# A change to a kernel

A Trainium2 kernel in raw Bass. Each change is traced through the code before it is run; then its result is given, and at the end why.

## The inputs

From the reference program:

~~~python
kernel_name = 'mk_seq_preln_d1_jaxref_r4_f6ece6'
~~~

The reference program's inputs, by name, type and shape:

~~~text
L0_attn_x: float32 [2, 2048, 256]
L0_attn_W1q: float32 [256, 256]
L0_attn_b1q: float32 [256]
L0_attn_W2q: float32 [256, 256]
L0_attn_b2q: float32 [256]
L0_attn_W1k: float32 [256, 256]
L0_attn_b1k: float32 [256]
L0_attn_W2k: float32 [256, 256]
L0_attn_b2k: float32 [256]
L0_attn_W1v: float32 [256, 256]
L0_attn_b1v: float32 [256]
L0_attn_W2v: float32 [256, 256]
L0_attn_b2v: float32 [256]
L0_attn_ln_w: float32 [256]
L0_attn_ln_b: float32 [256]
L0_ffn_tile_sigs: float32 [8, 32]
L0_ffn_W: float32 [8, 256, 256]
L0_ffn_b: float32 [8, 256]
~~~

## The kernel

This version passes the check below. Parts that the changes do not touch are left out, as marked.

~~~python
from contextlib import ExitStack
import concourse.bass as bass
from concourse import mybir
F32 = mybir.dt.float32
F32R = mybir.dt.float32r
I32 = mybir.dt.int32
ALU = mybir.AluOpType
ACT = mybir.ActivationFunctionType
AX_X = mybir.AxisListType.X
P = 128
NB = 2
T = 2048
C = 256
KC = C // P
GT = 512
CH = GT // P
PER = T // GT
STEPS = NB * PER
LAST = STEPS - 1
NT = 8
DP = 32
LOW = 32
EPS = 1e-5
# ... lines 24 to 30 stand in the diff
FILLS = 16
WARM = 24
SPLIT = ((0, 0), (0, 1), (1, 0))
Q, K, V = range(3)
SPLITS = PER * CH - 1
ROUTED = 25
def mk_seq_kernel(nc, x, w1, w2, bias_cols, rows3, sigs2, ffn_w, ffn_b, pe, out):
    sorted_rows = nc.dram_tensor("sorted_rows", [SLOTS * P, ROW], F32, kind="Internal").ap()
    slot_rows = sorted_rows.rearrange("(n p) d -> n p d", p=P)
    x_gbp = x.rearrange("b (g c p) d -> b g p c d", p=P, c=CH)
    out_rows = out.rearrange("b s d -> (b s) d")
    with ExitStack() as ctx:
        def sb(name, shape, dt=F32):
            return ctx.enter_context(nc.sbuf_tensor(name, shape, dt))
        def ps(name):
            return ctx.enter_context(nc.psum_tensor(name, [P, 512], F32))
        def sem(name):
# ... lines 48 to 54 stand in the diff
        row_stage = sb("row_stage", [P, 3, C])
        lnw_row, lnb_row, b2v_row = [row_stage[:, i] for i in range(3)]
        warm = sb("warm", [P, 1])
        ident = sb("ident", [P, P])
        tril = sb("tril", [P, P])
        half = sb("half", [P, CH])
        xt = [sb(f"xt{i}", [P, CH, C]) for i in range(2)]
        xres = [sb(f"xres{i}", [P, CH, ROW]) for i in range(2)]
        xn = sb("xn", [P, CH, C])
# ... lines 64 to 70 left out
        k32 = sb("k32", [P, KC, GT])
        v32 = sb("v32", [P, CH, C])
        sc32 = sb("sc32", [P, GT])
        xnT = sb("xnT", [P, 2, KC, GT], F32R)
        qT = sb("qT", [P, 2, KC, GT], F32R)
        kT = sb("kT", [P, 2, KC, GT], F32R)
# ... lines 77 to 79 left out
        state = sb("state", [P, 2, KC * C], F32R)
        cen = sb("cen", [P, CH, C])
        st2 = sb("st2", [P, CH, 6])
        mv2 = sb("mv2", [P, CH, 2])
        ve2 = sb("ve2", [P, CH])
        rs2 = sb("rs2", [P, CH])
        st3 = sb("st3", [P, CH, 6])
        mv3 = sb("mv3", [P, CH, 2])
        ve3 = sb("ve3", [P, CH])
        nm3 = sb("nm3", [P, CH])
# ... lines 90 to 93 left out
        w_ps = ps("w_ps")
# ... lines 95 to 125 left out
        k_hi = sem("k_hi")
        k_lo = sem("k_lo")
# ... lines 128 to 143 left out
        var2 = sem("var2")
        rstd2 = sem("rstd2")
        x1_made = sem("x1_made")
        stat3 = sem("stat3")
        aggr3 = sem("aggr3")
        var3 = sem("var3")
        rstd3 = sem("rstd3")
        shift3 = sem("shift3")
        row_out = [sem(f"row_out{i}") for i in range(2)]
        sgn = sb("sgn", [2 * DP, 2, NT])
        sgn_r = sb("sgn_r", [2 * DP, NT], F32R)
        sig_in = sb("sig_in", [2 * DP, NT])
        bias_raw = [sb(f"bias_raw{i}", [LOW + 1, C]) for i in range(2)]
        bias_hl = sb("bias_hl", [P, NT * C], F32R)
        ones_r = sb("ones_r", [P, P], F32R)
        blank = sb("blank", [P, ROW])
# ... lines 160 to 162 left out
        def carve(*dims):
# ... lines 164 to 167 left out
            assert carved[0] <= 4 * KC * C
# ... lines 169 to 171 left out
        rsc = carve(NT, NJ)
        req = carve(NT, NJ)
        rcand = carve(NT, NJ)
        onehot = carve(NT, NJ)
        ranks = carve(2, NT, NJ)
        incl = carve(NT, NJ)
        before = carve(NT, NJ)
        place = carve(NT, NJ)
        slot_t = carve(NT, NJ)
        blk_gt = carve(NT, NJ)
        past = carve(NSLOT, NT)
# ... lines 183 to 187 left out
        revt = sb("revt", [P, NT, NJ])
        keep = sb("keep", [P, NT, NJ])
        blk_edge = sb("blk_edge", [P, NT, NJ])
        slot_no = sb("slot_no", [P, NSLOT, NT])
        keep8 = sb("keep8", [P, NT])
        sums8 = sb("sums8", [P, 3, NT])
        nblk, ends, starts = [sums8[:, i] for i in range(3)]
        tile_f = sb("tile_f", [P, NSLOT])
        tile_i = sb("tile_i", [1, NSLOT], I32)
# ... lines 197 to 202 left out
        H_ROWS = 6 * GT // ROW
        T_ROWS = 12 * GT // ROW
        ALL_ROWS = H_ROWS + T_ROWS
        REUSED = SLOTS - ALL_ROWS
        in_hT = sb("slot_rows", [P, T_ROWS, ROW])
        def row_buf(n):
            i = n % ALL_ROWS
            if i < H_ROWS:
                return in_h32[:, i * ROW:i * ROW + ROW]
# ... lines 212 to 218 left out
        def y_bank(n):
            return [ring[2], w_ps][n % 2] if n < NSLOT else [o_ps[0], ring[2], o_ps[1], w_ps][n % 4]
# ... lines 221 to 226 left out
        rv = sem("rv")
        rp = sem("rp")
        wf_t = sem("wf_t")
        wf_hi = sem("wf_hi")
        wf_lo = sem("wf_lo")
# ... lines 232 to 240 left out
        y_ps = sem("y_ps")
# ... lines 242 to 247 left out
        def cols(c):
            return slice(c * P, (c + 1) * P)
# ... lines 250 to 256 left out
        def _(sp):
# ... lines 258 to 278 left out
            for s in range(LAST):
# ... lines 280 to 283 left out
                if s + 2 < NT:
# ... lines 285 to 295 left out
            sp.wait_ge(fill, FILLS * LAST + 14)
            for n in range(H_ROWS, NSLOT):
# ... lines 298 to 300 left out
            for n in range(NSLOT, SLOTS):
# ... lines 302 to 305 left out
        def _(te):
            def mm3(o, lhs, rhs, start=True, stop=True, check=False):
                n = len(lhs)
                for k in range(n):
                    for i, (a, c) in enumerate(SPLIT):
                        last = te.matmul(o, lhs[k][a], rhs[k][c], start=start and k == 0 and i == 0,
                                         stop=stop and k == n - 1 and i == 2, skip_group_check=check)
                return last
            def wpair(m, k, n0, n1):
                return [w_sp[:, m, a, k, n0:n1] for a in range(2)]
            def front_transposes(s, first):
                te.wait_ge(xn_done, s + 1)
                for k in range(KC):
                    if not first:
                        te.wait_ge(v_sum if k else ktok_lo, 2 * s)
# ... lines 321 to 328 stand in the diff
                        te.wait_ge(w_lo, m // 2 + 1)
                    for k in range(KC):
                        if m == 0:
                            te.wait_ge(xnT_lo, 2 * s + 1 + k)
                        last = mm3(ring[(2 + m) % 3][:, :], [wpair(m // 2, k, m % 2 * P, m % 2 * P + P)],
                                   [[xnT[:, a, k, :] for a in range(2)]], start=k == 0, stop=k == KC - 1)
                    last.then_inc(fill, 1)
            def front_qk(s, which, first):
                te.wait_ge(h_lo_dve, 3 * s + which + 1)
# ... lines 338 to 340 left out
                for j in (2 * which, 2 * which + 1):
# ... lines 342 to 345 left out
                    mm3(ring[(8 + j) % 3][:, :], [wpair(3 + which, k, j % 2 * P, j % 2 * P + P) for k in range(KC)],
                        [[hT[:, 2 * which + k, a, :] for a in range(2)] for k in range(KC)]).then_inc(fill, 1)
            def front_v(s, first):
# ... lines 349 to 352 left out
                for j in range(2):
# ... lines 354 to 357 left out
                    for c in (2 * j, 2 * j + 1):
                        last = mm3(ring[j][:, c % 2 * C:c % 2 * C + C],
                                   [[hT[:, 4 + k, a, cols(c)] for a in range(2)] for k in range(KC)],
                                   [wpair(5, k, 0, C) for k in range(KC)])
                    last.then_inc(fill, 1)
            def front_scores(s):
                te.wait_ge(q_lo, 2 * s + 2)
                te.wait_ge(k_lo, 2 * s + 2)
                if s:
                    te.wait_ge(sc_mask, s)
                for c in range(CH):
                    last = mm3(sc_ps[:, cols(c)], [[kT[:, a, k, cols(c)] for a in range(2)] for k in range(KC)],
                               [[qT[:, a, k, cols(c)] for a in range(2)] for k in range(KC)])
                last.then_inc(scores, 1)
            def front_ktok(s):
                for n in range(2):
# ... lines 374 to 377 left out
                    for i in range(4):
                        last = te.transpose(ring[(14 + n) % 3][:, cols(i)], k32[:, i % 2, cols(2 * n + i // 2)],
                                            ident[:, :])
                    last.then_inc(fill, 1)
            def back_chunk(s, c):
                i = CH * s + c
                if i >= 2:
                    te.wait_ge(o_cen, i - 1)
                o = o_ps[c % 2][:, 0:C]
                seen = has_state(s, c)
                if seen:
                    te.wait_ge(s_lo, splits_before(s, c))
                    mm3(o, [[qT[:, a, k, cols(c)] for a in range(2)] for k in range(KC)],
                        [[state[:, a, k * C:k * C + C] for a in range(2)] for k in range(KC)], stop=False)
                if c == 0:
                    te.wait_ge(v_lo, 2 * s + 2)
                    te.wait_ge(ktok_lo, 2 * s + 2)
                vs = [vtok[:, a, c, :] for a in range(2)]
                if not seen:
                    te.wait_ge(zeroed, s // PER + 1)
                if state_kept(s, c):
                    for k in range(KC):
                        last = mm3(s_ps[:, k * C:k * C + C], [[ktok[:, a, c, cols(k)] for a in range(2)]], [vs],
                                   start=False, check=True)
                    last.then_inc(s_ready, 1)
                if c == 0:
                    te.wait_ge(sc_lo, s + 1)
                mm3(o, [[scT[:, a, cols(c)] for a in range(2)]], [vs], start=not seen).then_inc(o_ready, 1)
# ... lines 406 to 412 stand in the diff
                                            tile_stage[t % 2][:, o, cols(k)], ident[:, :])
                last.then_inc(wf_t, 1)
            def route_scores():
                te.wait_ge(rv, 3)
                te.wait_ge(table_in, 16)
                for j in range(NJ):
                    last = te.matmul(sc_ps[:, j * NT:j * NT + NT], peT[:, cols(j)], sgn_r[:, :],
                                     start=True, stop=True)
                last.then_inc(rp, 1)
            def route_counts():
                te.wait_ge(rv, 9)
# ... lines 424 to 435 left out
            front_qk(0, 1, True)
            front_v(0, True)
            front_ktok(0)
            te.wait_ge(rv, 10)
            front_scores(0)
            for s in range(LAST):
                front_transposes(s + 1, False)
                back_chunk(s, 0)
# ... lines 444 to 459 stand in the diff
                if n >= 3:
                    te.wait_ge(xb_lo, n - 2)
                elif n == 0:
                    te.wait_ge(ktok_lo, 2 * STEPS)
                elif n == 1:
                    te.wait_ge(v_sum, 2 * STEPS)
                else:
                    te.wait_ge(sc_mask, STEPS)
                for k in range(KC):
# ... lines 469 to 483 stand in the diff
                        slot_transposes(n + 2)
# ... lines 485 to 498 stand in the diff
        def _(act):
            act.dma_start(sig_in[:, :], sigs2).then_inc(sigs_in, 16)
            act.dma_start(b_cols[:, :, :].rearrange("p a k -> p (a k)"), bias_cols).then_inc(small_in, 16)
            act.dma_start(row_stage[:, :, :], rows3.partition_broadcast(P)).then_inc(small_in, 16)
            act.wait_ge(consts, 3)
            nc.scalar.activation(warm[:, :], half[:, 0:1], ACT.Gelu)
            def xnT_rounded(s):
                for k in range(KC):
                    act.wait_ge(fill, FILLS * s + 1 + k)
                    nc.scalar.copy(xnT[:, 0, k, :], ring[k][:, :]).then_inc(xnT_hi, 1)
            def hidden(s, m):
# ... lines 510 to 513 left out
                nc.scalar.copy(hT[:, m, 0, :], h32[:, m, :]).then_inc(h_hi, 1)
# ... lines 515 to 520 left out
            def k_rounded(s):
                for j in range(2):
                    act.wait_ge(fill, FILLS * s + 11 + j)
                    nc.scalar.activation(k32[:, j, :], ring[(10 + j) % 3][:, :], ACT.Identity,
                                         bias=b2c[:, K, j:j + 1]).then_inc(k_full, 1)
                    act.wait_ge(k_full, 2 * s + 1 + j)
                    nc.scalar.copy(kT[:, 0, j, :], k32[:, j, :]).then_inc(k_hi, 1)
            def v_rounded(s):
                for j in range(2):
                    act.wait_ge(v_sum, 2 * s + 1 + j)
                    nc.scalar.copy(vtok[:, 0, 2 * j:2 * j + 2, :], v32[:, 2 * j:2 * j + 2, :]).then_inc(v_hi, 1)
            def scores_rounded(s):
                act.wait_ge(sc_mask, s + 1)
                nc.scalar.copy(scT[:, 0, :], sc32[:, :]).then_inc(sc_hi, 1)
            def ktok_rounded(s):
                for n in range(2):
                    act.wait_ge(fill, FILLS * s + 15 + n)
                    nc.scalar.copy(ktok[:, 0, 2 * n:2 * n + 2, :],
                                   ring[(14 + n) % 3][:, :].rearrange("p (c d) -> p c d", c=2)
                                   ).then_inc(ktok_hi, 1)
            def state_rounded(s, c):
                if state_kept(s, c):
                    act.wait_ge(s_ready, splits_before(s, c) + 1)
                    nc.scalar.copy(state[:, 0, :], s_ps[:, :]).then_inc(s_hi, 1)
            def lead_norm(s, cs):
                if cs[0] == 0:
                    act.wait_ge(shift1, s + 1)
                    act.wait_ge(fill, FILLS * (s - 1) + 2)
                for c in cs:
                    last = nc.scalar.activation(xn[:, c, :], xt[s % 2][:, c, :], ACT.Identity, bias=sh1[:, c:c + 1],
                                                scale=rs1[:, c:c + 1])
                if cs[-1] == CH - 1:
# ... lines 553 to 559 stand in the diff
            for i in range(6):
                if i < 3:
                    act.wait_ge(w_in[i], 16)
                else:
                    act.wait_ge(w_scaled, 1)
                    act.wait_ge(w_in[i], 16)
                nc.scalar.copy(w_sp[:, i, 0, :, :], w_stage[:, i, :, :]).then_inc(w_hi, 1)
                if i == 2:
# ... lines 568 to 573 left out
            act.dma_start(sorted_rows.rearrange("(n p) d -> p n d", p=P),
                          blank[:, :].unsqueeze(1).broadcast_to([P, SLOTS, ROW])).then_inc(blank_in, 16)
# ... lines 576 to 580 left out
            def slot_norm(n):
# ... lines 582 to 584 left out
                else:
                    act.wait_ge(fill, FILLS * LAST + 2)
                r = row_buf(n)
                nc.scalar.activation(xn[:, n % CH, :], r[:, 0:C], ACT.Identity, bias=r[:, SHIFT:SHIFT + 1],
                                     scale=r[:, RSTD:RSTD + 1]).then_inc(xnb_done, 1)
            def slot_rounded(n):
                act.wait_ge(xb_t, n + 1)
                if n == 0:
                    act.wait_ge(fill, FILLS * LAST + 8)
                nc.scalar.copy(xb_all[:, n % XB, 0, :], t_bank(n)[:, 0:C]).then_inc(xb_hi, 1)
            for s in range(LAST):
                xnT_rounded(s + 1)
                state_rounded(s, 0)
                hidden(s + 1, 0)
                hidden(s + 1, 1)
                state_rounded(s, 1)
# ... lines 601 to 611 stand in the diff
                q_rounded(s + 1)
                k_rounded(s + 1)
# ... lines 614 to 620 stand in the diff
            def slots(ns):
                for n in ns:
                    if n + 3 < SLOTS:
                        slot_norm(n + 3)
                    if n + 2 < SLOTS:
                        slot_rounded(n + 2)
# ... lines 627 to 638 stand in the diff
                dve.wait_ge(x_in[s % 2], 16 * (s // 2 + 1))
                for c in range(CH):
                    nc.vector.bn_stats(st1[:, c, :], xt[s % 2][:, c, :]).then_inc(stat1, 1)
            def lead_var(s):
                dve.wait_ge(stat1, CH * s + CH)
                alone(dve, gate_dve)
                for c in range(CH):
                    last = nc.vector.bn_aggr(mv1[:, c, :], st1[:, c, :])
                last.then_inc(aggr1, 1)
# ... lines 648 to 650 left out
                nc.vector.tensor_scalar(nm1[:, :], mv1[:, :, 0], -1.0, None, ALU.mult)
                nc.vector.tensor_scalar(ve1[:, :], mv1[:, :, 1], EPS, None, ALU.add).then_inc(var1, 1)
            def lead_norm(s):
# ... lines 654 to 656 left out
                for c in range(CH):
                    last = nc.vector.tensor_scalar(xn[:, c, :], xt[s % 2][:, c, :], mv1[:, c, 0:1], rs1[:, c:c + 1],
                                                   ALU.subtract, ALU.mult)
                last.then_inc(xn_done, 1)
            def xnT_rest(s):
                for k in range(KC):
                    dve.wait_ge(xnT_hi, 2 * s + 1 + k)
                    nc.vector.tensor_tensor(xnT[:, 1, k, :], ring[k][:, :], xnT[:, 0, k, :].bitcast(F32),
                                            ALU.subtract).then_inc(xnT_lo, 1)
            def h_rest(s, m):
                dve.wait_ge(h_hi, 6 * s + m + 1)
                nc.vector.tensor_tensor(hT[:, m, 1, :], h32[:, m, :], hT[:, m, 0, :].bitcast(F32),
                                        ALU.subtract).then_inc(h_lo_dve, 1)
            def q_rest(s):
                for j in range(2):
                    dve.wait_ge(q_hi, 2 * s + 1 + j)
# ... lines 673 to 683 stand in the diff
                    nc.vector.tensor_tensor(ktok[:, 1, 2 * n:2 * n + 2, :],
                                            ring[(14 + n) % 3][:, :].rearrange("p (c d) -> p c d", c=2),
                                            ktok[:, 0, 2 * n:2 * n + 2, :].bitcast(F32),
                                            ALU.subtract).then_inc(ktok_lo, 1)
            def v_biased(s, j):
                dve.wait_ge(fill, FILLS * s + 13 + j)
                nc.vector.tensor_tensor(v32[:, 2 * j:2 * j + 2, :], ring[j][:, :].rearrange("p (c d) -> p c d", c=2),
                                        b2v_row[:, :].unsqueeze(1).broadcast_to([P, 2, C]),
                                        ALU.add).then_inc(v_sum, 1)
            def scores_masked(s):
                dve.wait_ge(scores, s + 1)
                nc.vector.tensor_tensor(sc32[:, :].rearrange("p (c i) -> p c i", c=CH),
                                        sc_ps[:, :].rearrange("p (c i) -> p c i", c=CH),
                                        tril[:, :].unsqueeze(1).broadcast_to([P, CH, P]), ALU.mult).then_inc(sc_mask, 1)
            def scores_rest(s):
                dve.wait_ge(sc_hi, s + 1)
                nc.vector.tensor_tensor(scT[:, 1, :], sc32[:, :], scT[:, 0, :].bitcast(F32),
                                        ALU.subtract).then_inc(sc_lo, 1)
            def state_cleared():
                nc.vector.memset(s_ps[:, :], 0.0).then_inc(zeroed, 1)
            def state_rest(s, c):
                if state_kept(s, c):
                    dve.wait_ge(s_hi, splits_before(s, c) + 1)
                    nc.vector.tensor_tensor(state[:, 1, :], s_ps[:, :], state[:, 0, :].bitcast(F32),
                                            ALU.subtract).then_inc(s_lo, 1)
                    if s == PER - 1 and c == CH - 2:
                        dve.wait_ge(s_lo, SPLITS)
                        state_cleared()
            def out_centred(s, c):
                i = CH * s + c
                o = o_ps[c % 2][:, 0:C]
                dve.wait_ge(o_ready, i + 1)
                nc.vector.bn_stats(st2[:, c, :], o).then_inc(o_stat, 1)
                dve.wait_ge(o_stat, i + 1)
                alone(dve, gate_dve)
                nc.vector.bn_aggr(mv2[:, c, :], st2[:, c, :]).then_inc(o_aggr, 1)
# ... lines 720 to 754 stand in the diff
                                        ALU.subtract).then_inc(bias_lo, 1)
            done = [0]
            def link(ins):
                done[0] += 1
                ins.then_inc(rv, 1)
                dve.wait_ge(rv, done[0])
            def over_t(a):
                return a.unsqueeze(1).broadcast_to([P, NT, NJ])
            def over_j(a):
                return a.unsqueeze(2).broadcast_to([P, NT, NJ])
            def by_j(a):
                return a.rearrange("p t j -> p j t")
            def route_signs():
# ... lines 768 to 770 left out
                link(nc.vector.tensor_tensor(sgn_r[:, :], sgn[:, 0, :], sgn[:, 1, :], ALU.subtract))
            def route_argmax():
                dve.wait_ge(rp, 1)
                dve.wait_ge(rconst, 7)
                link(nc.vector.tensor_copy(rsc[:, :, :], sc_ps[:, 0:NJ * NT].rearrange("p (j t) -> p t j", t=NT)))
                link(nc.vector.tensor_reduce(rmax[:, :], by_j(rsc[:, :, :]), AX_X, ALU.max))
                link(nc.vector.tensor_tensor(req[:, :, :], rsc[:, :, :], over_t(rmax[:, :]), ALU.is_ge))
                link(nc.vector.tensor_tensor(rcand[:, :, :], req[:, :, :], revt[:, :, :], ALU.mult))
# ... lines 779 to 783 left out
            def route_blocks():
                link(nc.vector.tensor_tensor_scan(incl[:, :, :].rearrange("p t j -> p (t j)"),
                                                  keep[:, :, :].rearrange("p t j -> p (t j)"),
                                                  ranks[:, 1].rearrange("p t j -> p (t j)"), 0.0,
                                                  ALU.mult, ALU.add))
                link(nc.vector.tensor_tensor(blk_gt[:, :, :], over_j(incl[:, :, NJ - 1]), blk_edge[:, :, :],
                                             ALU.is_gt))
                link(nc.vector.tensor_reduce(nblk, blk_gt[:, :, :], AX_X, ALU.add))
                link(nc.vector.tensor_tensor_scan(ends, keep8[:, :], nblk, 0.0, ALU.mult, ALU.add))
                link(nc.vector.tensor_tensor(starts, ends, nblk, ALU.subtract))
            def route_slots():
                link(nc.vector.tensor_tensor(before[:, :, :], incl[:, :, :], ranks[:, 1], ALU.subtract))
                link(nc.vector.tensor_tensor(before[:, :, :], before[:, :, :], ranks[:, 0], ALU.add))
                link(nc.vector.scalar_tensor_tensor(out=place[:, :, :], in0=over_j(starts), scalar=float(P),
                                                    in1=before[:, :, :], op0=ALU.mult, op1=ALU.add))
                link(nc.vector.tensor_tensor(slot_t[:, :, :], place[:, :, :], onehot[:, :, :], ALU.mult))
                link(nc.vector.tensor_reduce(slot[:, :], by_j(slot_t[:, :, :]), AX_X, ALU.add))
            def route_tables():
                link(nc.vector.tensor_copy(slot_i[:, 0], slot[:, :]))
                link(nc.vector.tensor_scalar(slot_i[:, 1], slot[:, :], float(NSLOT * P), None, ALU.add))
                link(nc.vector.tensor_tensor(past[:, :, :], slot_no[:, :, :],
                                             ends.unsqueeze(1).broadcast_to([P, NSLOT, NT]), ALU.is_ge))
                link(nc.vector.tensor_reduce(tile_f[:, :], past[:, :, :], AX_X, ALU.add))
                link(nc.vector.tensor_scalar(tile_i[:, :], tile_f[0:1, :], float(NT - 1), None, ALU.min))
# ... lines 808 to 812 left out
            def weights_rest(ws):
                for i in ws:
                    dve.wait_ge(w_hi, i + 1)
                    nc.vector.tensor_tensor(w_sp[:, i, 1, :, :], w_stage[:, i, :, :],
                                            w_sp[:, i, 0, :, :].bitcast(F32), ALU.subtract).then_inc(w_lo, 1)
# ... lines 818 to 821 left out
            nc.vector.tensor_scalar(w_stage[:, 3, :, :], w_stage[:, 3, :, :], INV_SCALE, None,
                                    ALU.mult).then_inc(w_scaled, 1)
            weights_rest((3, 4, 5))
            dve.wait_ge(small_in, 32)
            nc.vector.tensor_scalar(b2c[:, Q, :], b2c[:, Q, :], INV_SCALE, None, ALU.mult).then_inc(w_scaled, 1)
            lead_stat(1)
            lead_var(1)
            h_rest(0, 0)
            route_argmax()
            for m in (2, 4):
                h_rest(0, m)
            route_ranks()
# ... lines 834 to 840 stand in the diff
            dve.wait_ge(consts, 4)
            scores_masked(0)
            scores_rest(0)
            xnT_rest(1)
            state_rest(0, 0)
            out_centred(0, 0)
            def slot_rest(n):
                dve.wait_ge(xb_hi, n + 1)
                nc.vector.tensor_tensor(xb_all[:, n % XB, 1, :], t_bank(n)[:, 0:C],
                                        xb_all[:, n % XB, 0, :].bitcast(F32), ALU.subtract).then_inc(xb_lo, 1)
            def slot_out(n):
                dve.wait_ge(y_ps, n + 1)
                r = row_buf(n)[:, 0:C]
                nc.vector.tensor_tensor(r, y_bank(n)[:, 0:C], r, ALU.add).then_inc(y_done, 1)
            def slots(ns):
                for n in ns:
                    if n + 2 < SLOTS:
                        slot_rest(n + 2)
                    slot_out(n)
            for s in range(LAST):
                state_rest(s, 1)
                out_centred(s, 1)
                if s == 0:
                    route_blocks()
                if s + 2 < STEPS:
                    lead_stat(s + 2)
                    lead_var(s + 2)
# ... lines 868 to 924 stand in the diff
            nc.gpsimd.memset(ident[:, :], 0.0).then_inc(consts, 1)
            pool.wait_ge(consts, 1)
# ... lines 927 to 932 stand in the diff
            def rstd_lead(s):
                pool.wait_ge(var1, s + 1)
                nc.gpsimd.tensor_tensor(rs1[:, :], ve1[:, :], half[:, :], ALU.pow).then_inc(rstd1, 1)
                pool.wait_ge(rstd1, s + 1)
                nc.gpsimd.tensor_tensor(sh1[:, :], nm1[:, :], rs1[:, :], ALU.mult).then_inc(shift1, 1)
            def residual(s):
                pool.wait_ge(x_in[s % 2], 16 * (s // 2 + 1))
                if s >= 2:
                    pool.wait_ge(row_out[s % 2], 64 * (s // 2))
                nc.gpsimd.iota(xres[s % 2][:, :, PLACE].bitcast(I32), [[P, CH]], base=s * GT, channel_multiplier=1)
                nc.gpsimd.tensor_tensor(xres[s % 2][:, :, 0:C], xt[s % 2][:, :, :],
                                        lnb_row[:, :].unsqueeze(1).broadcast_to([P, CH, C]),
                                        ALU.add).then_inc(res_done, 1)
            def h_rest(s, m):
                pool.wait_ge(h_hi, 6 * s + m + 1)
                nc.gpsimd.tensor_tensor(hT[:, m, 1, :], h32[:, m, :], hT[:, m, 0, :].bitcast(F32),
                                        ALU.subtract).then_inc(h_lo_pool, 1)
            def v_rest(s):
                for j in range(2):
                    pool.wait_ge(v_hi, 2 * s + 1 + j)
# ... lines 953 to 970 stand in the diff
                                            in_=xres[s % 2][:, c, :], in_offset=None).then_inc(row_out[s % 2], 16)
            pool.wait_ge(consts, 3)
            rstd_lead(0)
            nc.gpsimd.affine_select(out=tril[:, :], in_=tril[:, :], compare_op=ALU.is_ge, fill=0.0, base=0,
                                    pattern=[[1, P]], channel_multiplier=-1).then_inc(consts, 1)
            nc.gpsimd.memset(ones[:, :], 1.0).then_inc(rconst, 1)
            nc.gpsimd.memset(keep8[:, :], 1.0)
            nc.gpsimd.memset(keep[:, :, :], 1.0).then_inc(rconst, 1)
# ... lines 979 to 982 left out
            nc.gpsimd.iota(revt[:, :, :], [[-1, NT], [0, NJ]], base=NT, channel_multiplier=0, **exact)
            nc.gpsimd.iota(blk_edge[:, :, :], [[0, NT], [P, NJ]], base=0, channel_multiplier=0, **exact
                           ).then_inc(rconst, 1)
            nc.gpsimd.iota(slot_no[:, :, :], [[1, NSLOT], [0, NT]], base=0, channel_multiplier=0, **exact
# ... lines 987 to 991 left out
            nc.gpsimd.memset(blank[:, PLACE:PLACE + 1].bitcast(I32), NOWHERE).then_inc(blank_set, 1)
# ... lines 993 to 1003 left out
            for s in range(LAST):
                if s == 1:
                    pool.wait_ge(blank_in, 16)
                    pool.wait_ge(rv, ROUTED)
                if s:
                    rstd_x1(s - 1)
                    rows_sorted(s - 1, (0, 1))
# ... lines 1011 to 1013 left out
                if s:
                    rows_sorted(s - 1, (2, 3))
                h_rest(s + 1, 3)
                h_rest(s + 1, 5)
                rstd_out(s)
                residual(s + 1)
                v_rest(s + 1)
            def slots(ns):
                for n in ns:
                    pool.wait_ge(y_done, n + 1)
                    pool.indirect_dma_start(out=out_rows,
                                            out_offset=bass.IndirectOffsetOnAxis(
# ... lines 1026 to 1044 stand in the diff
    import math
    import numpy as np
    pos = np.arange(seq, dtype=np.float32)[:, None]
    step = np.arange(0, dim, 2, dtype=np.float32) * np.float32(-math.log(10000.0) / dim)
    angle = (pos * np.exp(step.astype(np.float64)).astype(np.float32)).astype(np.float64)
    table = np.zeros((seq, dim), dtype=np.float32)
    table[:, 0::2] = np.sin(angle)
    table[:, 1::2] = np.cos(angle)
    bits = np.ascontiguousarray(table.T).view(np.uint32)
# ... lines 1054 to 1058 left out
def kernel(**inputs):
# ... lines 1060 to 1065 left out
    col = lambda name: x[name].reshape(KC, P).T
# ... lines 1067 to 1084 left out
~~~

## The check

Each version is built for the chip and then run in the instruction-level simulator with its race detector on. The run must end, and the outputs must be finite and agree with the reference within bounds. A version can fail by a data race, a semaphore race, a deadlock, NaN or inf, wrong values, a read of memory that it has not written, or a refusal by the build. The simulator fills memory that was never written with NaN and refuses most reads of bytes that still belong to an earlier tile.

## Change 1, to the kernel above

~~~diff
--- before.py
+++ after.py
@@ -24,7 +24,7 @@
 INV_SCALE = float((C * 512) ** -0.5)
 NJ = T // P
 SHIFT, RSTD, PLACE = C, C + 1, C + 2
-ROW = C + 3
+ROW = C + 4
 NSLOT = NJ + NT - 1
 SLOTS = NB * NSLOT
 NOWHERE = 2 * NB * T
@@ -48,7 +48,7 @@
             return ctx.enter_context(nc.semaphore(name))
         w_stage = sb("w_stage", [P, 6, KC, C])
         w_sp = sb("w_sp", [P, 6, 2, KC, C], F32R)
-        wf = sb("wf", [P, NT, 2, KC * C], F32R)
+        wf = [[sb(f"wf{a}{k}", [P, NT * C], F32R) for k in range(KC)] for a in range(2)]
         b_cols = sb("b_cols", [P, 5, KC])
         b1c = b_cols[:, 0:3]
         b2c = b_cols[:, 3:5]
@@ -321,8 +321,17 @@
                     for c in range(CH):
                         last = te.transpose(ring[k][:, cols(c)], xn[:, c, cols(k)], ident[:, :])
                     last.then_inc(fill, 1)
+            tiles = []
+            def tile_number():
+                n = len(tiles)
+                if n < NSLOT:
+                    if n == 0:
+                        te.wait_ge(rv, ROUTED)
+                    tiles.append(te.value_load(tile_i[0:1, n:n + 1], min_val=0, max_val=NT - 1))
             def front_h(s, ms, first):
                 for m in ms:
+                    if 3 <= s < 7:
+                        tile_number()
                     if m >= 3:
                         te.wait_ge(gelu, 6 * s + m - 2)
                     if first and m % 2 == 0:
@@ -406,7 +415,7 @@
             def tile_weights(t):
                 te.wait_ge(tile_in[t % 2], 16 * (t // 2) + 16)
                 if t:
-                    te.wait_ge(wf_lo, t)
+                    te.wait_ge(wf_lo, KC * t)
                 for k in range(KC):
                     for o in range(KC):
                         last = te.transpose(w_ps[:, k * C + o * P:k * C + o * P + P],
@@ -444,16 +453,16 @@
                 front_h(s + 1, (0, 1), False)
                 back_chunk(s, 1)
                 front_h(s + 1, (2, 3), False)
-                tile_weights(s)
+                tile_weights(s + 1 if s else 0)
                 back_chunk(s, 2)
                 front_h(s + 1, (4, 5), False)
+                if s == 0:
+                    tile_weights(1)
                 back_chunk(s, 3)
                 front_qk(s + 1, 0, False)
                 front_qk(s + 1, 1, False)
                 front_v(s + 1, False)
                 front_ktok(s + 1)
-                if s + 1 == LAST:
-                    tile_weights(NT - 1)
                 front_scores(s + 1)
             def slot_transposes(n):
                 te.wait_ge(xnb_done, n + 1)
@@ -469,15 +478,15 @@
                     last = te.transpose(t_bank(n)[:, cols(k)], xn[:, n % CH, cols(k)], ident[:, :])
                 last.then_inc(xb_t, 1)
             def slot_products(n):
-                t = te.value_load(tile_i[0:1, n % NSLOT:n % NSLOT + 1], min_val=0, max_val=NT - 1)
+                t = tiles[n % NSLOT]
                 y = y_bank(n)[:, 0:C]
                 te.wait_ge(xb_lo, n + 1)
                 if y_before(n) is not None:
                     te.wait_ge(y_done, y_before(n) + 1)
                 te.matmul(y, ones_r[:, :], bias_hl[:, bass.ds(t * C, C)], start=True, stop=False)
                 mm3(y, [[xb_all[:, n % XB, a, cols(k)] for a in range(2)] for k in range(KC)],
-                    [[wf[:, bass.ds(t, 1), a, k * C:k * C + C].rearrange("p t c -> p (t c)") for a in range(2)]
-                     for k in range(KC)], start=False).then_inc(y_ps, 1)
+                    [[wf[a][k][:, bass.ds(t * C, C)] for a in range(2)] for k in range(KC)], start=False
+                    ).then_inc(y_ps, 1)
             def slots(ns):
                 for n in ns:
                     if n + 2 < SLOTS:
@@ -485,14 +494,12 @@
                     slot_products(n)
             slot_transposes(0)
             slot_transposes(1)
-            back_chunk(LAST, 0)
-            te.wait_ge(rv, ROUTED)
-            te.wait_ge(wf_lo, NT)
+            te.wait_ge(wf_lo, KC * NT)
             te.wait_ge(bias_lo, NT)
-            for c in range(1, CH):
-                slots((2 * c - 2, 2 * c - 1))
+            for c in range(CH):
+                slots((2 * c, 2 * c + 1))
                 back_chunk(LAST, c)
-            slots(range(2 * CH - 2, NSLOT))
+            slots(range(2 * CH, NSLOT))
             te.wait_ge(o_cen, CH * STEPS)
             slots(range(NSLOT, SLOTS))
         @block.scalar
@@ -553,7 +560,8 @@
                     last.then_inc(xn_done, 1)
             def tile_rounded(t):
                 act.wait_ge(wf_t, t + 1)
-                nc.scalar.copy(wf[:, t, 0, :], w_ps[:, :]).then_inc(wf_hi, 1)
+                for k in range(KC):
+                    nc.scalar.copy(wf[0][k][:, t * C:t * C + C], w_ps[:, k * C:k * C + C]).then_inc(wf_hi, 1)
                 act.wait_ge(bias_set, 1)
                 act.wait_ge(bias_in[t % 2], 16 * (t // 2) + 16)
                 nc.scalar.copy(bias_hl[0:LOW + 1, t * C:t * C + C], bias_raw[t % 2][:, :]).then_inc(bias_hi, 1)
@@ -601,11 +609,13 @@
                 hidden(s + 1, 2)
                 hidden(s + 1, 3)
                 state_rounded(s, 2)
-                tile_rounded(s)
+                tile_rounded(s + 1 if s else 0)
                 if s + 2 < STEPS:
                     lead_norm(s + 2, (0, 1))
                 hidden(s + 1, 4)
                 hidden(s + 1, 5)
+                if s == 0:
+                    tile_rounded(1)
                 if s + 2 < STEPS:
                     lead_norm(s + 2, (2, 3))
                 state_rounded(s, 3)
@@ -614,7 +624,6 @@
                 v_rounded(s + 1)
                 ktok_rounded(s + 1)
                 if s + 1 == LAST:
-                    tile_rounded(NT - 1)
                     slot_norm(0)
                     slot_norm(1)
                 scores_rounded(s + 1)
@@ -627,12 +636,10 @@
             slot_norm(2)
             slot_rounded(0)
             slot_rounded(1)
-            state_rounded(LAST, 0)
-            slots((0, 1))
-            state_rounded(LAST, 1)
-            slots((2, 3))
-            state_rounded(LAST, 2)
-            slots(range(4, SLOTS))
+            for c in range(CH):
+                slots((2 * c, 2 * c + 1))
+                state_rounded(LAST, c)
+            slots(range(2 * CH, SLOTS))
         @block.vector
         def _(dve):
             def lead_stat(s):
@@ -673,11 +680,10 @@
                     nc.vector.scalar_tensor_tensor(out=qT[:, 1, j, :], in0=ring[(8 + j) % 3][:, :],
                                                    scalar=b2c[:, Q, j:j + 1], in1=qT[:, 0, j, :].bitcast(F32),
                                                    op0=ALU.add, op1=ALU.subtract).then_inc(q_lo, 1)
-            def k_rest(s):
-                for j in range(2):
-                    dve.wait_ge(k_hi, 2 * s + 1 + j)
-                    nc.vector.tensor_tensor(kT[:, 1, j, :], k32[:, j, :], kT[:, 0, j, :].bitcast(F32),
-                                            ALU.subtract).then_inc(k_lo, 1)
+            def k_rest(s, j):
+                dve.wait_ge(k_hi, 2 * s + 1 + j)
+                nc.vector.tensor_tensor(kT[:, 1, j, :], k32[:, j, :], kT[:, 0, j, :].bitcast(F32),
+                                        ALU.subtract).then_inc(k_lo, 1)
             def ktok_rest(s):
                 for n in range(2):
                     dve.wait_ge(ktok_hi, 2 * s + 1 + n)
@@ -720,35 +726,36 @@
                 dve.wait_ge(o_aggr, i + 1)
                 nc.vector.scalar_tensor_tensor(out=cen[:, c, :], in0=o, scalar=mv2[:, c, 0:1], in1=lnw_row[:, :],
                                                op0=ALU.subtract, op1=ALU.mult).then_inc(o_cen, 1)
-            def out_var(cs=slice(0, CH)):
-                nc.vector.tensor_scalar(ve2[:, cs], mv2[:, cs, 1], EPS, None, ALU.add).then_inc(var2, 1)
-            def x1_final(s, cs, part=0):
-                if cs[0] == 0 or part:
-                    dve.wait_ge(rstd2, s + 1 + part)
+            def out_var():
+                nc.vector.tensor_scalar(ve2[:, :], mv2[:, :, 1], EPS, None, ALU.add).then_inc(var2, 1)
+            def x1_final(s, cs):
+                if cs[0] == 0:
+                    dve.wait_ge(rstd2, s + 1)
                     dve.wait_ge(res_done, s + 1)
                 for c in cs:
                     nc.vector.scalar_tensor_tensor(out=xres[s % 2][:, c, 0:C], in0=cen[:, c, :],
                                                    scalar=rs2[:, c:c + 1], in1=xres[s % 2][:, c, 0:C],
                                                    op0=ALU.mult, op1=ALU.add).then_inc(x1_made, 1)
-            def x1_stats(s, cs=range(CH)):
+            def x1_stats(s, cs):
                 dve.wait_ge(x1_made, CH * s + cs[-1] + 1)
                 for c in cs:
                     last = nc.vector.bn_stats(st3[:, c, :], xres[s % 2][:, c, 0:C])
-                last.then_inc(stat3, 1)
-            def x1_var(s, cs=range(CH), part=0):
-                dve.wait_ge(stat3, s + 1 + part)
+                if cs[-1] == CH - 1:
+                    last.then_inc(stat3, 1)
+            def x1_var(s):
+                dve.wait_ge(stat3, s + 1)
                 alone(dve, gate_dve)
-                for c in cs:
+                for c in range(CH):
                     last = nc.vector.bn_aggr(mv3[:, c, :], st3[:, c, :])
                 last.then_inc(aggr3, 1)
-                dve.wait_ge(aggr3, s + 1 + part)
-                cs = slice(cs[0], cs[-1] + 1)
-                nc.vector.tensor_scalar(nm3[:, cs], mv3[:, cs, 0], -1.0, None, ALU.mult)
-                nc.vector.tensor_scalar(ve3[:, cs], mv3[:, cs, 1], EPS, None, ALU.add).then_inc(var3, 1)
+                dve.wait_ge(aggr3, s + 1)
+                nc.vector.tensor_scalar(nm3[:, :], mv3[:, :, 0], -1.0, None, ALU.mult)
+                nc.vector.tensor_scalar(ve3[:, :], mv3[:, :, 1], EPS, None, ALU.add).then_inc(var3, 1)
             def tile_rest(t):
-                dve.wait_ge(wf_hi, t + 1)
-                nc.vector.tensor_tensor(wf[:, t, 1, :], w_ps[:, :], wf[:, t, 0, :].bitcast(F32),
-                                        ALU.subtract).then_inc(wf_lo, 1)
+                for k in range(KC):
+                    dve.wait_ge(wf_hi, KC * t + k + 1)
+                    nc.vector.tensor_tensor(wf[1][k][:, t * C:t * C + C], w_ps[:, k * C:k * C + C],
+                                            wf[0][k][:, t * C:t * C + C].bitcast(F32), ALU.subtract).then_inc(wf_lo, 1)
                 dve.wait_ge(bias_hi, t + 1)
                 nc.vector.tensor_tensor(bias_hl[LOW:LOW + 1, t * C:t * C + C], bias_raw[t % 2][LOW:LOW + 1, :],
                                         bias_hl[LOW:LOW + 1, t * C:t * C + C].bitcast(F32),
@@ -834,7 +841,8 @@
             dve.wait_ge(w_scaled, 2)
             q_rest(0)
             lead_norm(1)
-            k_rest(0)
+            k_rest(0, 0)
+            k_rest(0, 1)
             v_biased(0, 0)
             v_biased(0, 1)
             ktok_rest(0)
@@ -868,57 +876,56 @@
                 h_rest(s + 1, 0)
                 state_rest(s, 2)
                 out_centred(s, 2)
-                tile_rest(s)
+                tile_rest(s + 1 if s else 0)
                 if s == 0:
                     route_slots()
                 h_rest(s + 1, 2)
                 out_centred(s, 3)
                 out_var()
+                if s == 0:
+                    tile_rest(1)
                 h_rest(s + 1, 4)
                 q_rest(s + 1)
                 state_rest(s, 3)
                 x1_final(s, (0, 1))
-                k_rest(s + 1)
+                k_rest(s + 1, 0)
+                x1_final(s, (2,))
+                k_rest(s + 1, 1)
                 v_biased(s + 1, 0)
                 v_biased(s + 1, 1)
+                x1_final(s, (3,))
                 if s == 0:
                     route_tables()
+                x1_stats(s, (0, 1))
                 ktok_rest(s + 1)
                 if s + 1 == LAST:
-                    tile_rest(NT - 1)
+                    slot_rest(0)
                 scores_masked(s + 1)
-                x1_final(s, (2,))
+                x1_stats(s, (2, 3))
                 scores_rest(s + 1)
                 if s + 1 == LAST:
-                    slot_rest(0)
                     slot_rest(1)
+                    x1_var(s)
                 else:
                     xnT_rest(s + 2)
-                state_rest(s + 1, 0)
-                out_centred(s + 1, 0)
-                x1_final(s, (3,))
-                x1_stats(s)
-                x1_var(s)
-            part = (range(CH - 1), (CH - 1,))
-            slots((0, 1))
-            state_rest(LAST, 1)
-            out_centred(LAST, 1)
-            slots((2, 3))
-            state_rest(LAST, 2)
-            out_centred(LAST, 2)
-            out_var(slice(0, CH - 1))
-            slots((4,))
-            x1_final(LAST, part[0])
-            x1_stats(LAST, part[0])
-            x1_var(LAST, part[0])
-            slots((5,))
-            out_centred(LAST, CH - 1)
-            out_var(slice(CH - 1, CH))
-            slots((6,))
-            x1_final(LAST, part[1], 1)
-            x1_stats(LAST, part[1])
-            x1_var(LAST, part[1], 1)
-            slots(range(7, SLOTS))
+                    state_rest(s + 1, 0)
+                    out_centred(s + 1, 0)
+                    x1_var(s)
+            for c in range(CH):
+                slots((2 * c, 2 * c + 1))
+                state_rest(LAST, c)
+                out_centred(LAST, c)
+            out_var()
+            slots((8, 9))
+            x1_final(LAST, (0, 1))
+            slots((10,))
+            x1_final(LAST, (2, 3))
+            slots((11,))
+            x1_stats(LAST, (0, 1))
+            slots((12,))
+            x1_stats(LAST, (2, 3))
+            x1_var(LAST)
+            slots(range(13, SLOTS))
         @block.gpsimd
         def _(pool):
             pool.dma_start(peT, pe).then_inc(table_in, 16)
@@ -927,6 +934,8 @@
             nc.gpsimd.affine_select(out=ident[:, :], in_=ident[:, :], compare_op=ALU.not_equal, fill=1.0, base=0,
                                     pattern=[[-1, P]], channel_multiplier=1).then_inc(consts, 1)
             nc.gpsimd.memset(half[:, :], -0.5).then_inc(consts, 1)
+            for i in range(2):
+                nc.gpsimd.memset(xres[i][:, :, PLACE + 1:ROW], 0.0)
             nc.gpsimd.memset(tril[:, :], 1.0).then_inc(rconst, 1)
             pool.wait_ge(rconst, 1)
             exact = dict(allow_small_or_imprecise_dtypes=True)
@@ -953,18 +962,17 @@
                     nc.gpsimd.tensor_tensor(vtok[:, 1, 2 * j:2 * j + 2, :], v32[:, 2 * j:2 * j + 2, :],
                                             vtok[:, 0, 2 * j:2 * j + 2, :].bitcast(F32),
                                             ALU.subtract).then_inc(v_lo, 1)
-            def rstd_out(s, cs=slice(0, CH), part=0):
-                pool.wait_ge(var2, s + 1 + part)
-                nc.gpsimd.tensor_tensor(rs2[:, cs], ve2[:, cs], half[:, cs], ALU.pow).then_inc(rstd2, 1)
-            def rstd_x1(s, cs=slice(0, CH), part=0):
-                pool.wait_ge(var3, s + 1 + part)
-                nc.gpsimd.tensor_tensor(xres[s % 2][:, cs, RSTD], ve3[:, cs], half[:, cs], ALU.pow
-                                        ).then_inc(rstd3, 1)
-                pool.wait_ge(rstd3, s + 1 + part)
-                nc.gpsimd.tensor_tensor(xres[s % 2][:, cs, SHIFT], nm3[:, cs], xres[s % 2][:, cs, RSTD], ALU.mult
+            def rstd_out(s):
+                pool.wait_ge(var2, s + 1)
+                nc.gpsimd.tensor_tensor(rs2[:, :], ve2[:, :], half[:, :], ALU.pow).then_inc(rstd2, 1)
+            def rstd_x1(s):
+                pool.wait_ge(var3, s + 1)
+                nc.gpsimd.tensor_tensor(xres[s % 2][:, :, RSTD], ve3[:, :], half[:, :], ALU.pow).then_inc(rstd3, 1)
+                pool.wait_ge(rstd3, s + 1)
+                nc.gpsimd.tensor_tensor(xres[s % 2][:, :, SHIFT], nm3[:, :], xres[s % 2][:, :, RSTD], ALU.mult
                                         ).then_inc(shift3, 1)
-            def rows_sorted(s, cs, part=0):
-                pool.wait_ge(shift3, s + 1 + part)
+            def rows_sorted(s, cs):
+                pool.wait_ge(shift3, s + 1)
                 for c in cs:
                     at = slot_i[:, s // PER, CH * (s % PER) + c:CH * (s % PER) + c + 1]
                     pool.indirect_dma_start(out=sorted_rows, out_offset=bass.IndirectOffsetOnAxis(ap=at, axis=0),
@@ -1026,19 +1034,14 @@
                                                 ap=row_buf(n)[:, PLACE:PLACE + 1].bitcast(I32), axis=0),
                                             in_=row_buf(n)[:, 0:C], in_offset=None,
                                             bounds_check=NB * T - 1, oob_is_err=False).then_inc(sent[n >= REUSED], 16)
-            part = (slice(0, CH - 1), slice(CH - 1, CH))
             rstd_x1(LAST - 1)
             rows_sorted(LAST - 1, range(CH))
-            slots((0, 1))
-            rstd_out(LAST, part[0])
-            slots((2, 3))
-            rstd_x1(LAST, part[0])
-            rows_sorted(LAST, range(CH - 1))
-            rstd_out(LAST, part[1], 1)
-            slots((4, 5))
-            rstd_x1(LAST, part[1], 1)
-            rows_sorted(LAST, (CH - 1,), 1)
-            slots(range(6, SLOTS))
+            slots(range(6))
+            rstd_out(LAST)
+            slots((6, 7))
+            rstd_x1(LAST)
+            rows_sorted(LAST, range(CH))
+            slots(range(8, SLOTS))
             pool.wait_ge(sent[0], 16 * REUSED)
             pool.wait_ge(sent[1], 16 * (SLOTS - REUSED))
 def position_table(seq, dim):
~~~

### Trace

1. Inventory, in diff order.
 - `ROW` goes from C+3 to C+4, touching `xres`, `blank`, `sorted_rows` and `row_buf`.
 - `wf` becomes four tensors `wf[a][k]` of [P, NT*C].
 - `tile_number` loads 23 tile numbers on TensorE inside `front_h`.
 - `tile_weights` waits on `KC * t`, and tiles 1 to 7 move to earlier steps.
 - `slot_products` uses `tiles` and the new `wf`.
 - The TensorE tail loops over c from 0.
 - `tile_rounded` copies in two halves.
 - The ScalarE loop and tail are reordered.
 - `k_rest` takes j. The x1 functions lose their parts, and `tile_rest` is halved.
 - The VectorE loop and tail are reordered.
 - Pool zeroes the new `xres` column, and its tail loses its parts.

2. `ROW` = 260. H_ROWS = 3072//260 = 11 and T_ROWS = 6144//260 = 23, where 259 also gave 11 and 23. ALL_ROWS stays 34, SLOTS stays 46 and REUSED stays 12. Growth is 92 + 32 + 4 bytes a partition, which is small. `wf` keeps its 32 KiB in total.

3. Who writes column 259 of `xres`? `nc.gpsimd.memset(xres[i][:, :, PLACE + 1:ROW], 0.0)` covers 259:260. It stands on Pool ahead of the `tril` memset with its `rconst` increment and `pool.wait_ge(rconst, 1)`, all before any row DMA. The fill of `blank` lies in left-out lines, so its new column cannot be judged.

4. Does `tiles` hold enough entries? `front_h` is called with s = 3, 4, 5, 6 inside the window, six m values each, so 24 calls, capped at 23 = NSLOT. `n % NSLOT` stays in range for n up to 45. The first call waits `rv` for 25. VectorE reaches that in `route_tables` at its s = 0, while TensorE first asks at loop s = 2. No cycle arises there.

5. Tile order: TensorE does tiles 0 and 1 at s = 0, then s + 1, ending with tile 7 at s = 6. ScalarE and VectorE follow the same order. `wf_lo` now rises by 2 a tile, and the waits `KC * t` and `KC * NT` = 16 match that. At s = 0, `tile_weights(1)` needs `wf_lo` 2 from `tile_rest(0)`. That call stands behind `out_centred(0, 2)`, fed by `back_chunk(0, 2)`, which TensorE issues before `tile_weights(1)`. No cycle is seen. The loading of `tile_stage` and `bias_raw` lies in left-out SP lines.

6. Halved tile copies: ScalarE issues `w_ps[:, 0:C]` with `wf_hi` 2t+1, then `w_ps[:, C:2C]`. VectorE starts on half 0 at `dve.wait_ge(wf_hi, KC * t + k + 1)`, that is 2t+1, so its read can overlap the ScalarE read of half 1. `w_ps` is [P, 512] F32, one 2 KiB bank. The Trainium skill's PSUM page says that two engines reading one bank and quadrant at once collide, even at disjoint columns. This is a hazard on the chip; whether the race detector reports two reads is not established by the printed lines.

7. VectorE at s = 6, where s + 1 = LAST = 7, runs in this order: `ktok_rest(7)`, `slot_rest(0)`, `scores_masked(7)`, `x1_stats(6, (2, 3))`, `scores_rest(7)`, `slot_rest(1)`. The call `slot_rest(0)` has moved ahead of `scores_masked`. Its first line is `dve.wait_ge(xb_hi, n + 1)`, that is `xb_hi` >= 1.

8. Who raises `xb_hi`? Only `slot_rounded` on ScalarE: `nc.scalar.copy(xb_all[:, n % XB, 0, :], ...).then_inc(xb_hi, 1)`. Its first call, `slot_rounded(0)`, stands after the ScalarE loop, behind `slot_norm(2)`. The last ScalarE items at s = 6 are `ktok_rounded(7)`, `slot_norm(0)`, `slot_norm(1)`, `scores_rounded(7)`. The hunk's line numbers put `scores_rounded` last at old line 620, with the `slots` definition following at once.

9. What does `scores_rounded(7)` need? `act.wait_ge(sc_mask, s + 1)`, that is 8. `sc_mask` is raised only by `scores_masked` on VectorE: once for step 0 before the loop and once for each s from 0 to 5, giving 7 when s = 6 starts. The eighth comes from `scores_masked(7)`, which stands behind `slot_rest(0)`.

10. Can another engine break this circle? TensorE goes on through `front_scores(7)` to `slot_transposes(0)`, whose `ktok_lo` 16 is met by `ktok_rest(7)`, so `xb_t` may reach 1. That does not help, since ScalarE never arrives at `slot_rounded(0)`. Waits sit in each engine's own stream, so VectorE cannot pass over `xb_hi` and ScalarE cannot pass over `sc_mask`. VectorE waits for ScalarE and ScalarE waits for VectorE. In the version before the change, `slot_rest(0)` came after `scores_masked` and `scores_rest`, so the circle did not exist.

11. Remaining places. The TensorE tail does `slots((0, 1))`, then `back_chunk(7, 0)`. ScalarE does the same slots, then `state_rounded(7, 0)`, and VectorE does slots, `state_rest`, `out_centred`. These orders agree. Pool uses `slots(range(6))`, then `rstd_out(LAST)`, whose `var2` count of 8 comes from one `out_var` a step. `stat3` rises once a step, because only the call ending at chunk 3 increments it. These counts agree, though the tail is never reached.

12. Weighing: the wait circle at s = 6 is met on every schedule. VectorE stands at `xb_hi` >= 1 with the count at 0, and ScalarE stands at `sc_mask` >= 8 with the count at 7. The shared read of the `w_ps` bank comes earlier in the run but is only possible, as it is two reads and depends on what the detector counts. The forecast is a deadlock in the last loop step, with the bank conflict as the second candidate.

Verdict before the run: it deadlocks (chance of passing: 3 in 100).

### Result

The version failed with a data race.

~~~text
PsumBankConflict: PSUM bank conflict (core 0): DVE READ(w_ps) and the earlier Activation READ(w_ps) both use PSUM bank 7, partitions 0-31, and nothing orders them: the earlier instruction is Activation instruction #51 and engine DVE is only synchronized with Activation instructions through #50.
Prior Instruction I-3266 : ACT TensorCopy out=[dt.float32r@wf01_set:[[2048, 128], [1, 256]]] in=[dt.float32@w_ps_set+256:[[512, 128], [1, 256]]]  update:S[wf_hi]++1
Current Instruction I-4144 : DVE TensorTensor wait:S[wf_hi]>=1 out=[dt.float32r@wf10_set:[[2048, 128], [1, 256]]] in=[dt.float32@w_ps_set:[[512, 128], [1, 256]], dt.float32@wf00_set:[[2048, 128], [1, 256]]] op=AluOpType.subtract  update:S[wf_lo]++1
~~~

## Trying a fix

Step 6 found it: at t = 0, k = 0 VectorE passes `wf_hi` >= 1 while ScalarE instruction #51 reads `w_ps+256`, bank 7. Both halves must be counted first. Steps 7 to 10 hold too: `slot_rest(0)` must follow `scores_masked(s + 1)`.

~~~diff
--- before.py
+++ after.py
@@ -753,6 +753,6 @@
                 nc.vector.tensor_scalar(ve3[:, :], mv3[:, :, 1], EPS, None, ALU.add).then_inc(var3, 1)
             def tile_rest(t):
+                dve.wait_ge(wf_hi, KC * t + KC)
                 for k in range(KC):
-                    dve.wait_ge(wf_hi, KC * t + k + 1)
                     nc.vector.tensor_tensor(wf[1][k][:, t * C:t * C + C], w_ps[:, k * C:k * C + C],
                                             wf[0][k][:, t * C:t * C + C].bitcast(F32), ALU.subtract).then_inc(wf_lo, 1)
@@ -899,10 +899,9 @@
                 x1_stats(s, (0, 1))
                 ktok_rest(s + 1)
-                if s + 1 == LAST:
-                    slot_rest(0)
                 scores_masked(s + 1)
                 x1_stats(s, (2, 3))
                 scores_rest(s + 1)
                 if s + 1 == LAST:
+                    slot_rest(0)
                     slot_rest(1)
                     x1_var(s)
~~~

`wf_hi` reaches `KC * t + KC` only after both ScalarE reads of `w_ps`, and the next tile's copies wait behind `wf_lo`. With `scores_masked(7)` first, `sc_mask` reaches 8 and ScalarE arrives at `slot_rounded(0)`. The tail counts were followed without finding a cycle. The remaining risk is in left-out lines: the fill of `blank` at its new column and the waits of the SP loads. A pass is likelier than not. Chance of passing: 80 in 100.

The patched version passed the check.

The pass confirms that the two hunks together free the run of the bank conflict and of a deadlock; neither was run alone, and the patched version was not run on a chip. It cures the fault: both halves are counted before VectorE reads the bank. It gives up the overlap of the first subtraction with the second copy, and the early place of `slot_rest(0)`, which by the printed lines could also have stood directly after `scores_masked(s + 1)`; that place was not tried, and the waits of `slot_norm` are partly left out.

## Why change 1 failed

The rule goes by bank and quadrant, not by columns, and counts two reads: it stands on the Trainium skill's PSUM page, and the run's message applies it. Before the change, one copy of the whole bank with one increment, met by `dve.wait_ge(wf_hi, t + 1)`, covered every ScalarE read.

A chip would be harmed where the reads overlap in time: that page measured ScalarE-read against VectorE-read as an error in which colliding readers mostly get wrong data.

The second fault has its own rule: a wait must not stand ahead of the increment that its own producer needs first. Before the change `slot_rest(0)` stood behind `scores_masked` and `scores_rest`.

The trace in hindsight. Step 6 found the exact pair but left it open: "whether the race detector reports two reads is not established by the printed lines". Step 12 then ranked it as "only possible", below the deadlock. Step 6 had already cited the page's rule, which includes reads against reads, so two reads were no ground for that ranking. That the detector counts them too is shown by the message. The missing order is certain on every schedule, since a count of 1 never covers the k = 1 copy; only the overlap in time varies. Tile 0 is handled at s = 0, long before s = 6, so it is met first. Step 1 is off in a detail: tile 7 stays at s = 6 and only moves to an earlier place in that step.

The deadlock of steps 7 to 10 holds on the printed lines. It was not seen in a run, since the race stopped the check and the patched version mends both faults at once.

To carry over. When one PSUM copy is split into parts that each raise the semaphore, check that every part is ordered before or after each access by another engine to the same bank and quadrant, disjoint columns and pure reads included.
